# A change to a kernel

A Trainium2 kernel in raw Bass. Each change is traced through the code before it is run; then its result is given, and at the end why.

## The inputs

The reference program's inputs, by name, type and shape:

~~~text
L0_attn_x: float32 [1, 2048, 512]
L0_attn_ln1_g: float32 [512]
L0_attn_ln1_b: float32 [512]
L0_attn_ln2_g: float32 [512]
L0_attn_ln2_b: float32 [512]
L0_attn_tm_g: float32 [512]
L0_attn_tm_b: float32 [512]
L0_attn_time_decay: float32 [512]
L0_attn_time_first: float32 [512]
L0_attn_Wk: float32 [512, 512]
L0_attn_Wv: float32 [512, 512]
L0_attn_Wr: float32 [512, 512]
L0_attn_Wo: float32 [512, 512]
L0_attn_bo: float32 [512]
L0_attn_cm_g: float32 [512]
L0_attn_cm_b: float32 [512]
L0_attn_Wck: float32 [512, 2048]
L0_attn_Wcv: float32 [2048, 512]
L0_attn_Wcr: float32 [512, 512]
L0_ffn_gate_w: float32 [512, 32]
L0_ffn_e_bias: float32 [32]
L0_ffn_Wu: float32 [32, 512, 256]
L0_ffn_Wd: float32 [32, 256, 512]
L0_ffn_Wsu: float32 [512, 1024]
L0_ffn_Wsd: float32 [1024, 512]
~~~

## The kernel

This version passes the check below. Parts that the changes do not touch are left out, as marked.

~~~python
import concourse.bass as bass
from concourse import mybir
from contextlib import ExitStack
F = mybir.dt.float32
R = mybir.dt.float32r
HALF = mybir.dt.float16
I32 = mybir.dt.int32
U32 = mybir.dt.uint32
ALU = mybir.AluOpType
ACT = mybir.ActivationFunctionType
AX = mybir.AxisListType.X
P = 128
T, H = 2048, 512
NT = T // P
BT = 4
NB = NT // BT
BLK = BT * P
# ... lines 18 to 20 left out
SI = 1024
NSI = SI // P
# ... lines 23 to 25 left out
SLOT_TILES = T * TOPK // P + E
GROUP = 12
GROUP_MUL, GROUP_SHIFT = (1 << 17) // GROUP + 1, 17
PACK = 6
OWNER_BITS = 5
assert E == 1 << OWNER_BITS and SLOT_TILES % GROUP == 0 and GROUP % 4 == 0
assert all(n * GROUP_MUL >> GROUP_SHIFT == n // GROUP and n * GROUP_MUL < 1 << 24 for n in range(SLOT_TILES))
KB = 1024
SBUF0 = 16512
class Steps:
    def __init__(self, engine, sem, base=0):
        self.engine, self.sem, self.base, self.k = engine, sem, base, 0
    def do(self, instruction):
        self.k += 1
        instruction.then_inc(self.sem, 1)
        return self.k
    def sync(self, apart=False):
        (wait_apart if apart else type(self.engine).wait_ge)(self.engine, self.sem, self.base + self.k)
def wait_apart(engine, sem, value):
    engine.wait_ge(sem, value)
    engine.nop(nofuse=True)
def program(nc, a, out, scratch):
    ctx = ExitStack()
    sem_names = {}
    def sem(name):
        if name not in sem_names:
            sem_names[name] = ctx.enter_context(nc.semaphore(name))
        return sem_names[name]
    def at(name, shape, dt, kb):
        return nc.alloc_sbuf_tensor_at(name, shape, dt, offset=SBUF0 + int(kb * KB))
    with ctx:
        z_d = scratch("z_d", [T, H])
# ... lines 58 to 64 stand in the diff
        open_rows = shx_d[T - BLK:T].rearrange("(n p) (u d) -> p n u d", p=P, u=2)
        ident = at("ident", [P, P], F, 200.5)
        onesq = at("onesq", [P, P], F, 201)
        sbc = at("sbc", [P, H], F, 201.5)
        tf = at("tf", [P, C], F, 203.5)
        ages = at("ages", [P, NT], F, 203.5625)
        mean0 = at("mean0", [P, NT], F, 203.625)
        rstd0 = at("rstd0", [P, NT], F, 203.6875)
        zrow = at("zrow", [P, H], HALF, 203.75)
        nsc = at("nsc", [P, 16, BT], F, 204.75)
        nsci = at("nsci", [P, 2, BT], I32, 205)
        bns = at("bns", [P, BT, 6], F, 205.0625)
        bna = at("bna", [P, BT, 2], F, 205.1875)
        tri = at("tri", [P, P], HALF, 205.25)
        ones16 = at("ones16", [P, P], HALF, 205.5)
        wck = [[at(f"wck_{s}{q}", [P, C, BLK], R, 32 * n + 8 * q) for q in range(4)] for n, s in enumerate(("hi", "lo"))]
        wcr = [at(f"wcr_{s}", [P, C, H], R, 64 + 8 * n) for n, s in enumerate(("hi", "lo"))]
        g1b = at("g1b", [P, 2, H], F, 196.5)
        tdb = at("tdb", [P, H], F, 182)
        bob = at("bob", [P, H], F, 205.75)
        wo = at("wo", [P, C, H], F, 8)
        dec = at("dec", [P, 8, H], F, 16)
        pv = at("pv", [P, C, H], F, 16)
        tmp0 = at("tmp0", [P, BT, H], F, 24)
        xq = at("xq", [P, 8, H], F, 48)
        wv = at("wv", [P, C, H], F, 120)
        ages_row = at("ages_row", [P, T], F, 128)
        unused = at("unused", [P, T], F, 172.5)
        xs = at("xs", [P, C, BLK + 1], F, 186)
        mix = [[at(f"mix_{s}{n}", [P, C, BLK], R, kb) for s, kb in zip(("hi", "lo"), kbs)]
               for n, kbs in enumerate(((136, 144), (128, 172.5)))]
        wr = [at(f"wr_{s}", [P, C, H], R, kb) for s, kb in (("hi", 152.5), ("lo", 164.5))]
        wcv = [[at(f"wcv_{s}{n}", [P, C, H], R, kb) for s, kb in zip(("hi", "lo"), kbs)]
               for n, kbs in enumerate(((80, 88), (128, 172.5)))]
        mx = [at(f"mx{n}", [P, C, BLK], F, kb) for n, kb in enumerate((144, 172.5))]
        raws = {name: at(f"raw_{name}", [P, C, H], F, kb) for name, kb in (
# ... lines 101 to 103 left out
        zo = [at(f"zo{n}", [P, H], F, kb) for n, kb in enumerate((162.5, 194.5))]
        chain_f = at("chain_f", [P, 3, 12], F, 184)
        chain_i = at("chain_i", [P, 2, 12], I32, 184.25)
        tm_g, tm_b, decay, tf_g, om_g, tf_b, dsum, dwb, vm = (at(name, [P, C], F, 184.5 + n / 32) for n, name in enumerate(
# ... lines 108 to 110 left out
        bns0, bns1 = (at(name, [P, 4, 6], F, 185 + n / 4) for n, name in enumerate(("bns0", "bns1")))
        bna0, bna1 = (at(name, [P, 4, 2], F, 185.125 + n / 4) for n, name in enumerate(("bna0", "bna1")))
# ... lines 113 to 117 left out
        xcT = [at(f"xcT_{s}", [P, C, BLK + 1], R, 136 + 8.0625 * n) for n, s in enumerate(("hi", "lo"))]
        rc = at("rc", [P, BT, H], F, 152.5)
        ra = at("ra", [P, 2, BLK], F, 160.5)
        ksp = [at(f"ksp_{s}", [P, 2, BLK], R, 164.5 + 4 * n) for n, s in enumerate(("hi", "lo"))]
        hT = [at(f"hT_{c}", [P, 2, BLK], R, kb) for c, kb in enumerate((172.5, 176.5, 196, 186))]
# ... lines 123 to 128 left out
        wsu = [at(f"wsu_{s}", [P, C, SI], R, 16 * n) for n, s in enumerate(("hi", "lo"))]
        hT3 = at("hT3", [P, 2, C, BLK], R, 96)
        wsd = [at(f"wsd_{s}", [P, NSI, H], R, 32 + 16 * n) for n, s in enumerate(("hi", "lo"))]
# ... lines 132 to 134 left out
        big = [at(f"big{n}", [P, NT, E], F, kb) for n, kb in enumerate((186, 188, 190, 192, 196, 198))]
# ... lines 136 to 141 left out
        token = at("token", [P, NT], F, 181.375)
        four = at("four", [P, NT], F, 181.4375)
        before = at("before", [P, GROUPS, GROUPS], F, 181.5)
        top8 = at("top8", [P, NT, 8], F, 181.5625)
        ebias = at("ebias", [P, E], F, 200)
        small = at("small", [P, 8, NT * GROUPS], F, 182.1875)
        smi = at("smi", [P, 2, NT * GROUPS], I32, 184.1875)
        slot_i = at("slot_i", [P, TOPK, NT], I32, 184.6875)
        share = at("share", [P, NT, E], F, 158.5)
        ends_i = at("ends_i", [P, E], I32, 185.1875)
        owner_i = at("owner_i", [P, SLOT_TILES], I32, 185.3125)
        passes_i = at("passes_i", [P, 2], I32, 185.6875)
        rows_i = at("rows_i", [P, SLOT_TILES + GROUP], I32, 94.875)
        spare = at("spare", [P, SLOT_TILES], F, 207)
        hot_f = at("hot_f", [P, NT, SLOT_TILES], HALF, 194)
        WSLOTS = 8
        w8 = at("w8", [P, WSLOTS, C * EI + EI // P * H], F, 96)
        wu8, wd8 = w8[:, :, 0:C * EI], w8[:, :, C * EI:]
        XRING, YRING = 12, 6
        xg = [at(f"xg{n}", [P, H + E], F, 201 if n == XRING - 1 else 2.125 * (n % 6) + (185.75 if n < 6 else 80))
              for n in range(XRING)]
        xT4 = at("xT4", [P, 2, C * P], F, 180.5)
        a4 = at("a4", [P, 2, EI], F, 203.125)
        wus = [at(f"wus{n}", [P, C * EI], F, kb) for n, kb in enumerate((90.625, 160.5))]
        aT4 = at("aT4", [P, 2, 2, EI], R, 164.5)
        yo = [at(f"yo{n}", [P, H], F, kb) for n, kb in enumerate((172.5, 174.5, 176.5, 178.5, 198.5, 205.125))]
        wd_hi = [at(f"wd_hi{n}", [P, EI // P * H], R, kb) for n, kb in enumerate((72, 64, 168.5))]
        wd_lo = [at(f"wd_lo{n}", [P, EI // P * H], R, kb) for n, kb in enumerate((68, 76))]
# ... lines 170 to 177 stand in the diff
        def rsqrt_of(dve, st, v, y, half, magic, t):
            st.do(nc.vector.tensor_scalar(half, v.bitcast(I32), 1, None, ALU.logical_shift_right))
            st.sync()
            st.do(nc.vector.tensor_scalar(magic, half, -1.0, float(0x5F3759DF), ALU.mult, ALU.add))
            guess = magic.bitcast(F)
            for _ in range(3):
                st.sync()
                st.do(nc.vector.scalar_tensor_tensor(out=t, in0=guess, scalar=-0.5, in1=guess, op0=ALU.mult, op1=ALU.mult))
                st.sync()
                st.do(nc.vector.tensor_tensor(t, t, v, ALU.mult))
                st.sync()
                st.do(nc.vector.scalar_tensor_tensor(out=y, in0=t, scalar=1.5, in1=guess, op0=ALU.add, op1=ALU.mult))
                guess = y
            st.sync()
        def rsqrt(dve, st, v, y):
            rsqrt_of(dve, st, v, y, nsci[:, 0], nsci[:, 1], nsc[:, 15])
        STATS_STEPS = 2 * BT + 1
        def stats(dve, st, src, eps):
            for j in range(BT):
                st.do(nc.vector.bn_stats(bns[:, j], src[:, j]))
            st.sync(apart=True)
            for j in range(BT):
                st.do(nc.vector.bn_aggr(bna[:, j], bns[:, j]))
            st.sync()
            st.do(nc.vector.tensor_scalar(nsc[:, 1], bna[:, :, 1], eps, None, ALU.add))
            st.sync()
        SETS = ((0, 1), (2, 3, 4, 5), (6, 7, 8, 9), (10, 11, 12, 13), (14, 15))
        f1_flat = f1[:].rearrange("p a j d -> p (a j) d")
# ... lines 206 to 222 left out
        def dve_lo(dve, name):
            hi, lo = SPLITS[name]
            dve.wait_ge(sem("whi"), split_count(name))
            nc.vector.tensor_tensor(flat(lo), flat(raws[name]), flat(hi), ALU.subtract).then_inc(sem("wlo"), 1)
        def dve_params(dve, st):
# ... lines 228 to 231 left out
            st.do(nc.vector.tensor_tensor(om_g[:], tm_g[:], tf_g[:], ALU.subtract))
            st.do(nc.vector.tensor_copy(xs[:, :, 0:1], tf_b[:].unsqueeze(2)))
# ... lines 234 to 238 left out
        def dve_set(dve, st, g, middle=None):
# ... lines 240 to 243 left out
            for k, tile in enumerate(prev):
                st.do(nc.vector.bn_stats(bns1[:, k], xt(tile)))
            for k, tile in enumerate(cur):
                if tile == 1:
                    dve.wait_ge(sem("x1_in"), 16)
                elif tile % 2 == 0:
                    dve.wait_ge(sem(f"part_in{tile // 2}"), 16)
# ... lines 251 to 272 left out
            if cur:
# ... lines 274 to 276 left out
                for k, tile in enumerate(cur):
                    st.do(nc.vector.scalar_tensor_tensor(out=xt(tile), in0=xt(tile), scalar=bna0[:, k, 0:1],
                                                         in1=g1b[:, 0], op0=ALU.subtract, op1=ALU.mult))
# ... lines 280 to 282 left out
                for k, tile in enumerate(cur):
# ... lines 284 to 297 left out
        def pool_mix_lo(pool, b):
            hi, lo = mix[b % 2]
            for c in range(C):
                pool.wait_ge(sem("mixhi_in"), b * C + c + 1)
                nc.gpsimd.tensor_tensor(lo[:, c], mx[b % 2][:, c], hi[:, c], ALU.subtract).then_inc(sem("mixlo_in"), 1)
# ... lines 303 to 367 left out
        def stage1_scalar(act):
            for n, v in enumerate(("ln1_g", "ln1_b")):
# ... lines 370 to 428 left out
        def stage1_gpsimd(pool):
            nc.gpsimd.iota(ages[:], [[-P, NT]], base=T - 1, channel_multiplier=-1,
                           allow_small_or_imprecise_dtypes=True).then_inc(sem("ages_in"), 1)
            nc.gpsimd.iota(ages_row[:], [[1, T]], base=0, channel_multiplier=0,
# ... lines 433 to 435 left out
            nc.gpsimd.memset(zrow[:], 0.0).then_inc(sem("cst"), 1)
# ... lines 437 to 475 left out
        def pe_beta(pe):
            pe.wait_ge(sem("wv_in"), 16)
            pe.wait_ge(sem("pt_in"), 16 * 4)
            for h in range(C):
                for c in range(C):
                    i = nc.tensor.matmul(bank[7][:, h * P:(h + 1) * P], wv[:, c, h * P:(h + 1) * P],
                                         tm_b[:, c:c + 1].to_broadcast([P, P]),
# ... lines 483 to 526 left out
        def split_product(dst, lhs, rhs, n):
            parts = [(0, 0), (0, 1), (1, 0)]
            for c in range(n):
                for k, (l, r) in enumerate(parts):
# ... lines 531 to 541 left out
        def sp_raw(sp, name, rows):
            sp.dma_start(raws[name][:], rows).then_inc(sem(raw_loaded(name)[0]), 16)
        def sp_x(sp, n):
            sp.dma_start((f1_flat if n < 4 else xq[:])[:, 2 * (n % 4):2 * (n % 4) + 2], x_pairs[n]).then_inc(sem(f"part_in{n}"), 16)
# ... lines 546 to 558 left out
        def stage1_sync(sp):
# ... lines 560 to 563 left out
            for name, credit in (("u_in", 4), ("h_st", 16), ("kc_free", 2), ("klo_in", 2), ("vc_done", 2),
# ... lines 565 to 582 left out
            for n, v in enumerate(("ln2_g", "ln2_b", "cm_g", "cm_b")):
# ... lines 584 to 605 left out
        def xx(b, j):
            return f1[:, bass.ds(b & 1, 1), j].rearrange("p a d -> p (a d)")
        def dve_front_x(dve, b, x0=tmp):
            st = Steps(dve, sem("front_dve"), b * FRONT - (0 if isinstance(b, int) and b == 0 else BT))
            wait_apart(dve, sem("x2_in"), 32 if isinstance(b, int) else 16 * b + 16)
            if not isinstance(b, int):
                wait_apart(dve, sem("ht_st"), 16 * C * (b - 1) + 16)
                wait_apart(dve, sem("lg_in"), b - 1)
            for j in range(BT):
                st.do(nc.vector.tensor_scalar(x0[:, j], xx(b, j), mean0[:, bass.ds(b * BT + j, 1)],
                                              rstd0[:, bass.ds(b * BT + j, 1)], ALU.subtract, ALU.mult))
            return st
        def dve_front(dve, b, st=None, x0=tmp, before=()):
            if st is None:
                st = dve_front_x(dve, b)
            opening = isinstance(b, int) and b == 0
# ... lines 622 to 635 left out
            for n in (0, 2):
# ... lines 637 to 641 left out
                for j in range(BT):
                    st.do(nc.vector.scalar_tensor_tensor(out=to[:, j], in0=src[:, j], scalar=bna[:, j, 0:1],
                                                         in1=g2b[:, n], op0=ALU.subtract, op1=ALU.mult))
# ... lines 645 to 653 left out
        def dve_lo_xc(dve, b, first=False):
            for c in range(C):
                dve.wait_ge(sem("hiT_in"), b * C + c + 1)
                nc.vector.tensor_tensor(xcT[1][:, c, 1:BLK + 1], bank[TURNED[-1][c] if first else 6 + c % 2][:], xcT[0][:, c, 1:BLK + 1],
                                        ALU.subtract).then_inc(sem("loT_in"), 1)
# ... lines 659 to 663 left out
        def dve_tail_b(dve, b):
# ... lines 665 to 669 left out
            stats(dve, st, f1[:, bass.ds(b & 1, 1)].rearrange("p a j d -> p (a j) d"), EPS_OUT)
            rsqrt(dve, st, nsc[:, 1], nsc[:, 2])
            for j in range(BT):
                nc.vector.tensor_scalar(hb[:, j], xx(b, j), bna[:, j, 0:1], nsc[:, 2, j:j + 1],
                                        ALU.subtract, ALU.mult).then_inc(sem("h_in"), 1)
            dve.wait_ge(sem("h_in"), b * BT + BT)
            assert st.k == TAIL, (st.k, TAIL)
        def dve_lo_h(dve, b):
            for c in range(C):
                dve.wait_ge(sem("hiTH_in"), b * C + c + 1)
                nc.vector.tensor_tensor(hT[c][:, 1], bank[6 + c % 2][:], hT[c][:, 0],
                                        ALU.subtract).then_inc(sem("loTH_in"), 1)
        def stage2_vector(dve, front):
# ... lines 683 to 692 left out
            nc.vector.tensor_tensor(gw[:, :, 1], gwf[:], gw[:, :, 0], ALU.subtract).then_inc(sem("gwlo"), 1)
# ... lines 694 to 737 left out
        def act_inner_up(act, n, i, kc):
            act.wait_ge(sem("kc_in"), n + 1)
            act.wait_ge(sem("klo_in"), n + 1)
            nc.scalar.activation(ra[:, i % 2], bank[kc + i % 2][:], ACT.Relu).then_inc(sem("kc_free"), 1)
            act.wait_ge(sem("kc_free"), n + 3)
            nc.scalar.activation(ra[:, i % 2], ra[:, i % 2], ACT.Square).then_inc(sem("sq"), 1)
        def act_inner_hi(act, n, i):
            act.wait_ge(sem("sq"), n + 1)
            act.wait_ge(sem("vc_done"), n + 1)
            nc.scalar.activation(ksp[0][:, i % 2], ra[:, i % 2], ACT.Copy).then_inc(sem("khi_in"), 1)
# ... lines 748 to 758 left out
        def act_router_behind(act, b, i):
# ... lines 760 to 762 left out
            if i == TH_AT + 2:
                wait_apart(act, sem("tsc_in"), b + 1)
                nc.scalar.activation(scores[:, bass.ds(b * BT, BT)].rearrange("p j e -> p (j e)"), bank[6][:, 0:BT * E],
                                     ACT.Sigmoid).then_inc(sem("sc_in"), 1)
        EARLY = {0: "wcv2", 1: "wck1", 2: "wck2", 3: "wck3", 5: "wcv3"}
        def act_block2(act, b, first=False, last=False):
# ... lines 769 to 779 left out
        def stage2_scalar(act):
# ... lines 781 to 784 left out
            act_block2(act, NB - 1, last=True)
        def pool_inner(pool, n, i):
            pool.wait_ge(sem("khi_in"), n + 1)
            nc.gpsimd.tensor_tensor(ksp[1][:, i % 2], ra[:, i % 2], ksp[0][:, i % 2],
                                    ALU.subtract).then_inc(sem("klo_in"), 1)
        def stage2_gpsimd(pool):
            with pool.Fori(0, NB) as b:
                for i in range(NCI):
                    pool_inner(pool, b * NCI + i, i)
# ... lines 794 to 797 left out
        def pe_inner_down(pe, n, i, last, rhs, to=0, rows=range(BT)):
            pe.wait_ge(sem("klo_in"), n + 3)
            for j in rows:
                for k, (l, r) in enumerate(((0, 0), (0, 1), (1, 0))):
                    m = nc.tensor.matmul(bank[to + j][:], ksp[l][:, i % 2, j * P:(j + 1) * P], rhs(r),
                                         start=i == 0 and k == 0, stop=i == last and k == 2)
                if to and i == last:
                    m.then_inc(sem("sum3"), 1)
            if not (to and i == last) and rows[-1] == BT - 1:
# ... lines 807 to 849 left out
        def pe_turn_xc(pe, b, c):
            opening = isinstance(b, int) and b == 0
            rows = tmp0 if opening else f2
# ... lines 853 to 859 left out
            for j in range(BT):
                m = nc.tensor.transpose(to[:, j * P:(j + 1) * P], rows[:, j, c * P:(c + 1) * P], ident[:])
            m.then_inc(sem("trT_in"), 1)
        def pe_block2(pe, b, first=False, last=False):
# ... lines 864 to 871 left out
            def down(i, rows=range(BT)):
# ... lines 873 to 875 left out
                pe_inner_down(pe, b * NCI + i, i, NCI - 1, lambda s: vring[:, i % 4, s * H:(s + 1) * H], rows=rows)
# ... lines 877 to 882 left out
            for i in (NCI - 2, NCI - 1):
                if not last:
# ... lines 885 to 888 left out
        def stage2_tensor(pe):
# ... lines 890 to 894 left out
            pe_block2(pe, NB - 1, last=True)
        hT_rows = hT_d.rearrange("b p s c t -> b c p s t")
        def sp_tail2(sp, b):
            wait_apart(sp, sem("xp_in"), b * BT + BT)
            sp.dma_start(xp_rows[bass.ds(b, 1)].rearrange("a p j d -> p (a j) d"),
                         f1[:, bass.ds(b & 1, 1)].rearrange("p a j d -> p (a j) d")).then_inc(sem("xp_st"), 16)
            wait_apart(sp, sem("h_in"), b * BT + BT)
            sp.dma_start(h_rows[bass.ds(b, 1)].rearrange("a p j d -> p (a j) d"), hb[:]).then_inc(sem("h_st"), 16)
        def sp_hT(sp, b):
            for c in range(C):
                wait_apart(sp, sem("loTH_in"), 8 + b * C + c + 1)
                sp.dma_start(hT_rows[bass.ds(b, 1), c].rearrange("a p s t -> p (a s) t"),
                             hT[c][:].bitcast(F)).then_inc(sem("ht_st"), 16)
        def sp_block2(sp, b, first=False, last=False):
# ... lines 909 to 915 left out
            if not last:
# ... lines 917 to 919 left out
                sp.dma_start(f2[:], z_rows[bass.ds(b + 1, 1)].rearrange("a p j d -> p (a j) d")).then_inc(sem("zl_in"), 16)
            for i in range(4):
                ring(i)
            if not first:
                sp_tail2(sp, b - 1)
                if not last:
                    wait_apart(sp, sem("xp_st"), 16 * b)
                    sp.dma_start(f1[:, bass.ds((b + 1) & 1, 1)].rearrange("p a j d -> p (a j) d"),
                                 x_rows[bass.ds(b + 1, 1)].rearrange("a p j d -> p (a j) d")).then_inc(sem("x2_in"), 16)
# ... lines 929 to 940 left out
        def stage2_sync(sp):
# ... lines 942 to 945 left out
            sp_block2(sp, NB - 1, last=True)
        N3 = NB * NCI
        def pe_block3(pe, b, router=False, between={}):
            pe.wait_ge(sem("hb_in"), 16 * b + 16)
            def down(i, rows=range(BT)):
# ... lines 951 to 956 left out
                pe_inner_down(pe, N3 + b * NSI + i, i, NSI - 1, lambda s: wsd[s][:, i], rows=rows)
            rhs = lambda s, c: hTb[:, bass.ds(b & 1, 1), s, c].rearrange("p a t -> p (a t)")
            def up(i):
                pe.wait_ge(sem(f"wsu_lo{i // 4}"), i % 4 // 2 + 1)
                pe_inner_up(pe, N3 + b * NSI + i, i, wsu, rhs)
            for i in range(NSI):
                pe_inner(pe, NB - 1, i, N3 + b * NSI + i, up, down, router, NB * BT)
# ... lines 964 to 967 left out
            down(NSI - 2)
            down(NSI - 1)
# ... lines 970 to 997 left out
        def lo3(engine, ops, *parts):
            for which, k in parts:
                engine.wait_ge(sem("w3hi"), ORDER3.index((which, k)) + 1)
                hi, src = part3(0, which, k)
                ops.tensor_tensor(part3(1, which, k)[0], src, hi, ALU.subtract).then_inc(sem(f"ws{which}_lo{k // 2}"), 1)
        LATE3 = {2: 4, 3: 5, 4: 6, 5: 7}
        def act_block3(act, b, router=False, last=False):
            for i in range(NSI):
                act_inner(act, N3 + b * NSI + i, i, NB - 1 if router else None)
# ... lines 1007 to 1010 left out
            if not last:
                act_rows3(act, b, router)
        def act_rows3(act, b, router=False):
            act.wait_ge(sem("vc_done"), 2 + N3 + (b + 1) * NSI)
# ... lines 1015 to 1019 left out
        def stage3_scalar(act):
# ... lines 1021 to 1023 left out
            act_block3(act, 2, last=True)
        def pool_numbers(pool):
# ... lines 1026 to 1030 left out
            nc.gpsimd.iota(spare[:], [[0, SLOT_TILES // 2], [P, 2]], base=T + 1, channel_multiplier=1,
# ... lines 1032 to 1036 left out
        def pool_block3(pool, b, first=False, last=False):
            for i in range(NSI):
                pool_inner(pool, N3 + b * NSI + i, i)
# ... lines 1040 to 1043 left out
                if last and i == NSI - 2:
                    first_gathers(pool, 0, 3)
            if last:
                first_gathers(pool, 3, XRING - 3)
        def stage3_gpsimd(pool):
            pool_block3(pool, 0, first=True)
            pool_block3(pool, 1)
            pool_block3(pool, NB - 2, last=True)
# ... lines 1052 to 1061 left out
        wu_rows = a["L0_ffn_Wu"].rearrange("e (c p) i -> e p c i", p=P)
        wd_rows = a["L0_ffn_Wd"].rearrange("e (c p) i -> e p c i", p=P)
        def load_up(sp, e, s):
            sp.dma_start(wu8[:, s].rearrange("p (c n) -> p c n", c=C),
                         wu_rows[bass.ds(e, 1)].rearrange("a p c i -> p (a c) i")).then_inc(sem(f"w4_in{s % 4}"), 16)
        def load_down(sp, e, s):
            sp.dma_start(wd8[:, s].rearrange("p (c n) -> p c n", n=H),
                         wd_rows[bass.ds(e, 1)].rearrange("a p c i -> p (a c) i")).then_inc(sem(f"w4_in{s % 4}"), 16)
        def load(sp, e, s):
            load_up(sp, e, s)
            load_down(sp, e, s)
        def landed(sp, r, s):
            wait_apart(sp, sem(f"w4_in{s}"), 32 * r + 32)
            sp.sem_inc(sem("win"), 1)
        def first_experts(sp):
            sp.wait_ge(sem("wsu_lo1"), 2)
            sp.wait_ge(sem("wsd_lo1"), 2)
            sp.wait_ge(sem("lg_in"), NB)
            sp.wait_ge(sem("xp_st"), 16 * NB)
            for s in range(4):
                load(sp, s, s)
        def second_experts(sp):
            for s in range(4):
                landed(sp, 0, s)
            for s in range(4, WSLOTS - 1):
                load(sp, s, s)
        def eighth_expert(sp):
            sp.wait_ge(sem("rows_in"), 1)
            sp.wait_ge(sem("share_st"), 16)
# ... lines 1091 to 1096 stand in the diff
            sp.wait_ge(sem("ht_st"), 16 * C + 16)
            sp.wait_ge(sem("rcp_in"), NB * BT)
            sp_hTb(sp, 0)
            sp_raw3(sp, 2)
            sp_tail2(sp, NB - 1)
            sp_raw3(sp, 3)
            sp_hT(sp, NB - 1)
            sp.wait_ge(sem("hb_in"), 16)
            sp.wait_ge(sem("vc_done"), 2 + N3)
            sp_hTb(sp, 1)
            for n in range(BT):
                for u in range(2):
                    sp.dma_start(open_rows[:, n, u], zrow[:].bitcast(F)).then_inc(sem("spare_st"), 16)
            for b in range(NB - 1):
                if b == 0:
                    sp.wait_ge(sem("kc_in"), N3 + NSI)
                    sp.wait_ge(sem("hb_in"), 16 * 2)
                    sp_hTb(sp, 2)
                if b == 1:
                    first_experts(sp)
                    sp.wait_ge(sem("share_in"), 1)
                    sp.wait_ge(sem("h_st"), 16 * NB + 16)
                    sp.dma_start(share_rows, share[:]).then_inc(sem("share_st"), 16)
                    second_experts(sp)
                if b == 2:
                    eighth_expert(sp)
                sp.wait_ge(sem("sh_in"), (b + 1) * BT)
                sp.dma_start(shx_rows[b], so[:]).then_inc(sem("bs_st"), 16)
        def routing_vector(dve):
# ... lines 1126 to 1136 left out
            per_tile = lambda m: m.unsqueeze(2).to_broadcast([P, NT, E])
            tt(sfc, sc, ebias[:].unsqueeze(1).to_broadcast([P, NT, E]), ALU.add)
# ... lines 1139 to 1152 left out
            other, own = gs.unsqueeze(2).to_broadcast(shape4), gs.unsqueeze(3).to_broadcast(shape4)
# ... lines 1154 to 1158 left out
            tt(eq4, eq4, before[:].unsqueeze(1).to_broadcast(shape4), ALU.mult)
# ... lines 1160 to 1163 left out
            tt(g8, g8, small[:, 1].unsqueeze(2).to_broadcast([P, NT * GROUPS, 8]), ALU.mult)
# ... lines 1165 to 1171 left out
            ones_row = onesq[:, 0:1].to_broadcast([P, NT * E])
# ... lines 1173 to 1177 left out
            tt(room, small[:, 3, 0:NT], room, ALU.subtract)
# ... lines 1179 to 1192 left out
            tt(wb, wb, per_tile(four[:]), ALU.subtract)
# ... lines 1194 to 1210 left out
            tt(first, ends, tiles_of, ALU.subtract)
# ... lines 1212 to 1214 left out
            tt(wc, wc, first.unsqueeze(1).to_broadcast([P, NT, E]), ALU.add)
# ... lines 1216 to 1226 left out
            for k in range(TOPK):
# ... lines 1228 to 1230 left out
                st.do(v.tensor_tensor(hot_p[:, k % 2], iota_p[:].unsqueeze(1).to_broadcast([P, NT, P]),
                                      col(r).unsqueeze(2).to_broadcast([P, NT, P]), ALU.is_equal))
                shape_q = [P, NT, SLOT_TILES]
                run(v.tensor_tensor(hot_f[:], iota_q[:].unsqueeze(1).to_broadcast(shape_q),
                                    col(q).unsqueeze(2).to_broadcast(shape_q), ALU.is_equal))
                v.tensor_tensor(hot_q[:, k % 2], hot_f[:], token[:].unsqueeze(2).to_broadcast(shape_q),
                                ALU.mult).then_inc(sem("hot_in"), 1)
                dve.wait_ge(sem("hot_in"), k + 1)
            for m in range(SLOT_TILES // E):
                sh = [P, E, E]
                run(v.tensor_tensor(cmp4[:], ends.unsqueeze(1).to_broadcast(sh),
                                    iota_q[:, m * E:(m + 1) * E].unsqueeze(2).to_broadcast(sh), ALU.is_le))
# ... lines 1243 to 1260 left out
            filled, row = (small[:, n:n + 2].rearrange("p a b -> p (a b)")[:, 0:SLOT_TILES] for n in (0, 2))
            run(v.tensor_copy(filled, bank[6][:, 0:SLOT_TILES]))
            run(v.scalar_tensor_tensor(out=row, in0=filled, scalar=0.0, in1=spare[:], op0=ALU.is_equal, op1=ALU.mult))
            run(v.scalar_tensor_tensor(out=row, in0=filled, scalar=-1.0, in1=row, op0=ALU.add, op1=ALU.add))
            st.do(v.memset(rows_i[:, SLOT_TILES:], 0))
            st.sync()
            v.tensor_copy(rows_i[:, 0:SLOT_TILES], row).then_inc(sem("rows_in"), 1)
            for s in range(XRING):
                if s == 6:
                    dve.wait_ge(sem("kc_in"), N3 + 2 * NSI)
                v.memset(xg[s][:], 0.0).then_inc(sem("xg_zero"), 1)
        N4 = N3 + (NB - 1) * NSI
        def passes_of(engine):
            return engine.value_load(passes_i[0:1, 0:1], min_val=E // GROUP - 1, max_val=PASSES - 1)
        PASSES = SLOT_TILES // GROUP
        def owners(engine, g, n=GROUP):
            for k in range(n):
                if k % PACK == 0:
                    word = engine.value_load(owner_i[0:1, bass.ds(g + k, 1)], min_val=0,
                                             max_val=(1 << OWNER_BITS * PACK) - 1)
                yield k, (word >> OWNER_BITS * (k % PACK)) & E - 1
        def owners_apart(engine, g, n):
            for k in range(n):
                j = k % (PACK - 2)
                if j == 0:
                    word = engine.value_load(owner_i[0:1, bass.ds(g + k - 2, 1)], min_val=0,
# ... lines 1287 to 1292 left out
        def slot_of(ring, e):
            return ring[:, bass.ds(e & WSLOTS - 1, 1)].rearrange("p a n -> p (a n)")
        def wd_parts(t):
            return wd_hi[(t + 1) % 3][:], wd_lo[t % 2][:]
        def up3(pe, i):
            pe_inner_up(pe, N4 + i, i, wsu, lambda s, c: hT3[:, s, c], kc=6)
        def down3(pe, i):
            pe_inner_down(pe, N4 + i, i, NSI - 1, lambda s: wsd[s][:, i], to=2)
        def stage4_tensor(pe, down2):
            def tin(i, t, u):
                s = t % XRING
                pe.wait_ge(sem(f"xg_in{s}"), x_count(i, t))
                pe.wait_ge(sem("xt4"), GROUP * i + t + 1)
# ... lines 1306 to 1325 left out
            def step(i, t, more=True):
                g, u = GROUP * i + t, t % 2
                up(g, u)
                if more:
                    tin(i, t + 2, u)
                down(g - 2, u, t - 2)
            down2(NSI - 2)
            pe.wait_ge(sem("owner_in"), 1)
            passes = passes_of(pe)
            pe.wait_ge(sem("rows_in"), 1)
            tin(0, 0, 0)
            tin(0, 1, 1)
            down2(NSI - 1)
            pe.wait_ge(sem("kc_free"), N4 + 2)
            up(0, 0)
            tin(0, 2, 0)
            up(1, 1)
            tin(0, 3, 1)
            pe.wait_ge(sem("sh_in"), (NB - 1) * BT)
            with pe.Fori(0, PASSES - 1) as i, pe.If(i < passes):
                for k in range(GROUP):
                    step(i, 2 + k)
            n = GROUP - 2
            for k in range(n):
                step(passes, 2 + k, more=k < n - 2)
            final = GROUP * passes + GROUP - 1
            pe.wait_ge(sem("hb_in"), 16 * (NB - 1 + PIECES))
            up3(pe, 0)
            down(final - 1, 0, GROUP - 2)
            up3(pe, 1)
            down(final, 1, GROUP - 1)
            for i in range(2, NSI):
                up3(pe, i)
# ... lines 1359 to 1364 stand in the diff
                act.wait_ge(sem("u4"), g + 1)
                nc.scalar.activation(xT4[:, u], bank[6 + u][:], ACT.Copy).then_inc(sem("xt4"), 1)
            def relu(g, u):
                act.wait_ge(sem("u4"), g + 3)
                act.wait_ge(sem("al4"), g + 1)
                nc.scalar.activation(a4[:, u], bank[4 + u][:, 0:EI], ACT.Relu).then_inc(sem("r4"), 1)
            def a_hi(g, u):
                act.wait_ge(sem("s4"), g + 1)
                act.wait_ge(sem("d4"), g + 1)
                nc.scalar.activation(aT4[:, u, 0], a4[:, u], ACT.Copy).then_inc(sem("ah4"), 1)
            def w_hi(g, t, e):
                if not (isinstance(g, int) and g < 3):
                    act.wait_ge(sem("d4"), g)
                wait_apart(act, sem("win"), e + 1)
                nc.scalar.activation(wd_parts(t)[0], slot_of(wd8, e), ACT.Copy).then_inc(sem("wh4"), 1)
            def take_y(i, t, u, e, first=False):
# ... lines 1381 to 1387 stand in the diff
                g, u = GROUP * i + t, t % 2
                relu(g, u)
                if more:
                    x_in(g + 2, u)
                a_hi(g - 1, 1 - u)
                w_hi(g, t, e)
                take_y(i, t - 2, u, before, first)
            act.wait_ge(sem("owner_in"), 1)
            passes = passes_of(act)
            early = first_owners(act, YRING + 2)
            act.wait_ge(sem("kc_in"), N4)
            w_hi(0, 0, early[0])
# ... lines 1400 to 1406 stand in the diff
            w_hi(1, 1, early[1])
            relu(1, 1)
            x_in(3, 1)
            act.wait_ge(sem("bs_st"), 16 * NB)
            for t in range(2, YRING + 2):
                step(0, t, early[t - 2], early[t], first=True)
            with act.Fori(0, PASSES - 1) as i, act.If(i < passes):
                for k, before, e in owners_apart(act, GROUP * i + YRING + 2, GROUP):
                    step(i, YRING + 2 + k, before, e)
            n = GROUP - YRING - 2
            for k, before, e in owners_apart(act, GROUP * passes + YRING + 2, n + 2):
                t = YRING + 2 + k
                if k < n:
                    step(passes, t, before, e, more=k < n - 2)
                else:
                    if k == n:
                        a_hi(GROUP * passes + GROUP - 1, 1)
                    act_inner_up(act, N4 + k - n, k - n, kc=6)
                    take_y(passes, t - 2, t % 2, before)
                    act_inner_hi(act, N4 + k - n, k - n)
        def stage4_vector(dve):
            def w_copy(t, e):
                wait_apart(dve, sem("win"), e + 1)
                nc.vector.tensor_copy(wus[t % 2][:], slot_of(wu8, e)).then_inc(sem("wc4"), 1)
            def square4(g, u):
                dve.wait_ge(sem("r4"), g + 3)
                nc.vector.tensor_tensor(a4[:, u], a4[:, u], a4[:, u], ALU.mult).then_inc(sem("s4"), 1)
            def a_lo(g, u):
                dve.wait_ge(sem("ah4"), g + 1)
                nc.vector.tensor_tensor(aT4[:, u, 1], a4[:, u], aT4[:, u, 0], ALU.subtract).then_inc(sem("al4"), 1)
            def w_lo(g, t, e):
                hi, lo = wd_parts(t)
                dve.wait_ge(sem("d4"), g + 1)
                dve.wait_ge(sem("wh4"), g + 1)
                nc.vector.tensor_tensor(lo, slot_of(wd8, e), hi, ALU.subtract).then_inc(sem("wl4"), 1)
            def step(g, t, e, ahead, more=True):
                square4(g, t % 2)
                if more:
                    w_copy(t, ahead)
                a_lo(g - 1, 1 - t % 2)
                w_lo(g, t, e)
            dve.wait_ge(sem("owner_in"), 1)
            passes = passes_of(dve)
            early = first_owners(dve, 4)
            w_copy(0, early[0])
            w_lo(0, 0, early[0])
            dve.wait_ge(sem("klo_in"), N4 + 2)
            w_copy(1, early[1])
            square4(0, 0)
            w_copy(2, early[2])
            square4(1, 1)
            w_copy(3, early[3])
            a_lo(0, 0)
            w_lo(1, 1, early[1])
            with dve.Fori(0, PASSES - 1) as i, dve.If(i < passes):
                for k, e, ahead in owners_apart(dve, GROUP * i + 4, GROUP):
                    step(GROUP * i + 2 + k, 2 + k, e, ahead)
            rest, n = GROUP * passes, GROUP - 2
# ... lines 1465 to 1470 stand in the diff
                                    in_offset=bass.IndirectOffsetOnAxis(ap=row.bitcast(U32), axis=0),
                                    bounds_check=T - 1, oob_is_err=False).then_inc(sem(f"xg_in{t % XRING}"), 16)
        def first_gathers(pool, first, n):
            if first == 0:
                pool.wait_ge(sem("rows_in"), 1)
                pool.wait_ge(sem("h_st"), 16 * NB + 16)
                pool.wait_ge(sem("share_st"), 16)
            for t in range(first, first + n):
                pool.wait_ge(sem("xg_zero"), t + 1)
                gather(pool, t, rows_i[:, t:t + 1])
        def stage4_gpsimd(pool):
# ... lines 1482 to 1491 stand in the diff
                nc.gpsimd.tensor_copy(tile[:, at:at + n], rows_i[:, bass.ds(first, n)]).then_inc(sem(name), 1)
            def landed_rows(i, first):
                for s in range(first, first + HALF_PASS):
                    wait_apart(pool, sem(f"xg_in{s}"), x_count(i, s))
            def first_pass():
                for k in range(GROUP):
                    add_rows(0, k, rows_i[:, k:k + 1])
                    gather(pool, k, rows_i[:, GROUP + k:GROUP + k + 1])
                    if k == HALF_PASS:
                        for n in range(2):
                            copy_rows(idc, "idc_in", HALF_PASS * n, HALF_PASS, 2 * GROUP + HALF_PASS * n)
                            copy_rows(idy, "idy_in", HALF_PASS * n, HALF_PASS, GROUP + HALF_PASS * n)
            def whole_pass(i, last=False):
                for k in range(GROUP):
                    if k in (0, HALF_PASS):
                        if not last:
                            wait_apart(pool, sem("idc_in"), 2 * i + k // HALF_PASS)
                        wait_apart(pool, sem("idy_in"), 2 * i + k // HALF_PASS)
                    if k == 3:
                        copy_rows(idy, "idy_in", HALF_PASS, HALF_PASS, GROUP * i + HALF_PASS)
                        if not last:
                            landed_rows(i, HALF_PASS)
                            copy_rows(idc, "idc_in", HALF_PASS, HALF_PASS, GROUP * i + GROUP + HALF_PASS)
                    if k == 9 and not last:
# ... lines 1516 to 1528 stand in the diff
            with pool.Fori(1, PASSES - 1) as i, pool.If(i < passes):
                whole_pass(i)
            whole_pass(passes, last=True)
        def stage4_sync(sp):
            sp.wait_ge(sem("owner_in"), 1)
            with sp.Fori(1, E // WSLOTS) as r:
                for s in range(WSLOTS):
                    end = sp.value_load(ends_i[0:1, bass.ds(WSLOTS * r + s - WSLOTS, 1)], min_val=1, max_val=SLOT_TILES)
                    wait_apart(sp, sem("u4"), end + 2)
                    landed(sp, 2 * r + s // 4 - 1, s % 4)
                    load_up(sp, WSLOTS * r + s, s)
                    wait_apart(sp, sem("d4"), end + 2)
                    load_down(sp, WSLOTS * r + s, s)
            for s in range(4):
                landed(sp, E // 4 - 1, s)
            end = sp.value_load(ends_i[0:1, E - WSLOTS + 1:E - WSLOTS + 2], min_val=1, max_val=SLOT_TILES)
            for n in range(PIECES):
                wait_apart(sp, sem("d4"), end + 2 + 2 * n)
                s, c = n // 2, slice(n % 2 * 2, n % 2 * 2 + 2)
                sp.dma_start(hT3[:, s, c].bitcast(F), hT_d[NB - 1][:, s, c]).then_inc(sem("hb_in"), 16)
        part_rows = lambda m: m[0:T - BLK].rearrange("(p n r) d -> p n (r d)", p=P, n=PARTS)
# ... lines 1550 to 1557 stand in the diff
            for n in range(PARTS):
                sp.wait_ge(sem("o5"), n + 1)
                sp.dma_start(part_rows(out[0])[:, n], last[0][:, n]).then_inc(sem("o_st"), 16)
            for j in range(BT):
                sp.wait_ge(sem("o5"), PARTS + 1 + j + 1)
                sp.dma_start(rest_rows(out[0])[:, j], rest[0][:, j]).then_inc(sem("o_st"), 16)
# ... lines 1564 to 1572 stand in the diff
                dve.wait_ge(sem("sum3"), j + 1)
                nc.vector.tensor_tensor(rest[0][:, j], rest[0][:, j], bank[2 + j][:], ALU.add).then_inc(sem("o5"), 1)
        def stage5_scalar(act):
# ... lines 1576 to 1582 stand in the diff
            stage1_sync(sp)
            stage2_sync(sp)
            stage3_sync(sp)
            stage4_sync(sp)
            stage5_sync(sp)
        @block.gpsimd
        def _(pool):
            stage1_gpsimd(pool)
            stage2_gpsimd(pool)
            stage3_gpsimd(pool)
            stage4_gpsimd(pool)
            stage5_gpsimd(pool)
        @block.scalar
        def _(act):
            stage1_scalar(act)
            stage2_scalar(act)
            stage3_scalar(act)
            stage4_scalar(act)
            stage5_scalar(act)
        @block.vector
        def _(dve):
            front = stage1_vector(dve)
            stage2_vector(dve, front)
            routing_vector(dve)
            stage4_vector(dve)
            stage5_vector(dve)
        @block.tensor
        def _(pe):
            stage1_tensor(pe)
# ... lines 1612 to 1614 left out
def kernel(**inputs):
# ... lines 1616 to 1625 left out
    out = nc.dram_tensor("out", (1, T, H), _mybir.dt.float32, kind="ExternalOutput").ap()
# ... lines 1627 to 1629 left out
~~~

## The check

Each version is built for the chip and then run in the instruction-level simulator with its race detector on. The run must end, and the outputs must be finite and agree with the reference within bounds. A version can fail by a data race, a semaphore race, a deadlock, NaN or inf, wrong values, a read of memory that it has not written, or a refusal by the build. The simulator fills memory that was never written with NaN and refuses most reads of bytes that still belong to an earlier tile.

## Change 1, to the kernel above

~~~diff
--- before.py
+++ after.py
@@ -58,7 +58,8 @@
         wcv_d = scratch("wcv_d", [NCI, P, 2 * H])
         h_d = scratch("h_d", [T, H + E])
         hT_d = scratch("hT_d", [NB, P, 2, C, BLK])
-        res_d, shx_d = (scratch(name, [T + 2 * P, H]) for name in ("res_d", "shx_d"))
+        SUMS = 3
+        res_d, shx_d, add_d = sums = [scratch(name, [T + 2 * P, H]) for name in ("res_d", "shx_d", "add_d")]
         z_rows, xp_rows, h_rows = (m.rearrange("(b j p) d -> b p j d", j=BT, p=P) for m in (z_d, res_d[0:T], h_d[:, 0:H]))
         share_rows = h_d[:, H:H + E].rearrange("(n p) e -> p n e", p=P)
         shx_rows = shx_d[0:T].rearrange("(b j p) d -> b p j d", j=BT, p=P)
@@ -170,8 +171,8 @@
         idc = at("idc", [P, GROUP], I32, 94.625)
         idy = at("idy", [P, GROUP], I32, 94.75)
         PARTS = 6
-        last = [at(f"last{n}", [P, PARTS, 2 * H], F, kb) for n, kb in enumerate((112, 136))]
-        rest = [at(f"rest{n}", [P, BT, H], F, kb) for n, kb in enumerate((64, 72))]
+        last = [at(f"last{n}", [P, PARTS, 2 * H], F, kb) for n, kb in enumerate((112, 136, 172.5))]
+        rest = [at(f"rest{n}", [P, BT, H], F, kb) for n, kb in enumerate((64, 72, 80))]
         bank = [ctx.enter_context(nc.psum_tensor(f"bank{i}", [P, 512], F)) for i in range(8)]
         block = ctx.enter_context(nc.Block())
         RSQRT_STEPS = 2 + 9
@@ -1091,6 +1092,8 @@
             load(sp, WSLOTS - 1, WSLOTS - 1)
         def stage3_sync(sp):
             sp.dma_start(ebias[:], a["L0_ffn_e_bias"].partition_broadcast(P)).then_inc(sem("eb_in"), 16)
+            zero = zrow[:].bitcast(F).unsqueeze(1).to_broadcast([P, 2 * NT, H // 2])
+            sp.dma_start(add_d[0:T].rearrange("(p n) (u d) -> p (n u) d", p=P, u=2), zero).then_inc(sem("spare_st"), 16)
             sp.wait_ge(sem("trT_in"), NB * C)
             sp_raw3(sp, 0)
             sp_raw3(sp, 1)
@@ -1359,6 +1362,8 @@
                 down3(pe, i - 2)
             down3(pe, NSI - 2)
             down3(pe, NSI - 1)
+        def scattered(i, k):
+            return 16 * GROUP // SUMS * i + 16 * (k // SUMS)
         def stage4_scalar(act):
             def x_in(g, u):
                 act.wait_ge(sem("t4"), g + 1)
@@ -1381,7 +1386,7 @@
                 g = GROUP * i + t
                 act.wait_ge(sem("d4"), g + 3)
                 if not first:
-                    act.wait_ge(sem(f"y_st{u}"), (g - u) * 8 - 8 * YRING + 16)
+                    act.wait_ge(sem(f"y_st{t % SUMS}"), scattered(i, t - YRING) + 16)
                 nc.scalar.activation(yo[t % YRING][:], bank[u][:], ACT.Copy,
                                      scale=xg[t % XRING][:, bass.ds(H + e, 1)]).then_inc(sem("y4"), 1)
             def step(i, t, before, e, more=True, first=False):
@@ -1400,7 +1405,7 @@
             x_in(0, 0)
             x_in(1, 1)
             act_rows3(act, NB - 2)
-            act.wait_ge(sem("spare_st"), 16 * 2 * BT)
+            act.wait_ge(sem("spare_st"), 16 * 2 * BT + 16)
             relu(0, 0)
             x_in(2, 0)
             a_hi(0, 0)
@@ -1465,6 +1470,10 @@
             for k, e, ahead in owners_apart(dve, rest + 4, n):
                 step(rest + 2 + k, 2 + k, e, ahead, more=k < n - 2)
             a_lo(rest + GROUP - 1, 1)
+            for i in range(2):
+                dve.wait_ge(sem("khi_in"), N4 + i + 1)
+                nc.vector.tensor_tensor(ksp[1][:, i % 2], ra[:, i % 2], ksp[0][:, i % 2],
+                                        ALU.subtract).then_inc(sem("klo_in"), 1)
         HALF_PASS, PIECES = GROUP // 2, 4
         def gather(pool, t, row):
             pool.indirect_dma_start(out=xg[t % XRING][:], out_offset=None, in_=h_d,
@@ -1482,10 +1491,10 @@
             def add_rows(i, k, row):
                 g = GROUP * i + k
                 wait_apart(pool, sem("y4"), g + 3)
-                u = k % 2
-                if not isinstance(g, int) or g > 1:
-                    wait_apart(pool, sem(f"y_st{u}"), (g - u) * 8)
-                pool.indirect_dma_start(out=(res_d, shx_d)[u], out_offset=bass.IndirectOffsetOnAxis(ap=row.bitcast(U32), axis=0),
+                u = k % SUMS
+                if not isinstance(g, int) or g >= SUMS:
+                    wait_apart(pool, sem(f"y_st{u}"), scattered(i, k))
+                pool.indirect_dma_start(out=sums[u], out_offset=bass.IndirectOffsetOnAxis(ap=row.bitcast(U32), axis=0),
                                         in_=yo[k % YRING][:], in_offset=None, bounds_check=T - 1, oob_is_err=False,
                                         compute_op=ALU.add).then_inc(sem(f"y_st{u}"), 16)
             def copy_rows(tile, name, at, n, first):
@@ -1516,13 +1525,11 @@
                         copy_rows(idy, "idy_in", 0, HALF_PASS, GROUP * i + GROUP)
                         landed_rows(i + 1, 0)
                         copy_rows(idc, "idc_in", 0, HALF_PASS, GROUP * i + 2 * GROUP)
-                    if last and k == GROUP - 1:
-                        pool_inner(pool, N4, 0)
                     add_rows(i, k, idy[:, k:k + 1])
                     if not last:
                         gather(pool, k, idc[:, k:k + 1])
             passes = passes_of(pool)
-            pool.wait_ge(sem("spare_st"), 16 * 2 * BT)
+            pool.wait_ge(sem("spare_st"), 16 * 2 * BT + 16)
             pool.wait_ge(sem("bs_st"), 16 * NB)
             pool.wait_ge(sem("xp_st"), 16 * NB)
             first_pass()
@@ -1550,8 +1557,8 @@
         rest_rows = lambda m: m[T - BLK:T].rearrange("(j p) d -> p j d", p=P)
         def stage5_sync(sp):
             passes = passes_of(sp)
-            for u, rows in enumerate((res_d, shx_d)):
-                wait_apart(sp, sem(f"y_st{u}"), 8 * GROUP * passes + 8 * GROUP)
+            for u, rows in enumerate(sums):
+                wait_apart(sp, sem(f"y_st{u}"), scattered(passes, GROUP))
                 for n in range(PARTS):
                     sp.dma_start(last[u][:, n], part_rows(rows)[:, n]).then_inc(sem(f"part_in{n}"), 16)
                 sp.dma_start(rest[u][:], rest_rows(rows)).then_inc(sem(f"part_in{PARTS}"), 16)
@@ -1564,9 +1571,13 @@
             sp.wait_ge(sem("o_st"), 16 * (PARTS + BT))
         def stage5_vector(dve):
             for n in range(PARTS):
-                dve.wait_ge(sem(f"part_in{n}"), 16 + 32)
+                dve.wait_ge(sem(f"part_in{n}"), 16 + 16 * SUMS)
+                nc.vector.tensor_tensor(last[1][:, n], last[1][:, n], last[2][:, n], ALU.add).then_inc(sem("s5"), 1)
+                dve.wait_ge(sem("s5"), n + 1)
                 nc.vector.tensor_tensor(last[0][:, n], last[0][:, n], last[1][:, n], ALU.add).then_inc(sem("o5"), 1)
-            dve.wait_ge(sem(f"part_in{PARTS}"), 16 + 32)
+            dve.wait_ge(sem(f"part_in{PARTS}"), 16 + 16 * SUMS)
+            nc.vector.tensor_tensor(rest[1][:], rest[1][:], rest[2][:], ALU.add).then_inc(sem("s5"), 1)
+            dve.wait_ge(sem("s5"), PARTS + 1)
             nc.vector.tensor_tensor(rest[0][:], rest[0][:], rest[1][:], ALU.add).then_inc(sem("o5"), 1)
             dve.wait_ge(sem("o5"), PARTS + 1)
             for j in range(BT):
@@ -1576,7 +1587,8 @@
             for i in range(2, NSI):
                 act_inner(act, N4 + i, i, kc=6)
         def stage5_gpsimd(pool):
-            for i in range(1, NSI):
+            pool.wait_ge(sem("klo_in"), 2 + N4 + 2)
+            for i in range(2, NSI):
                 pool_inner(pool, N4 + i, i)
         @block.sync
         def _(sp):
~~~

### Trace

1. Hunks in order.
 - Scratch: adds `add_d`, `SUMS = 3` and the list `sums`.
 - SBUF: adds `last[2]` at 172.5 KB and `rest[2]` at 80 KB.
 - `stage3_sync`: one new zeroing DMA from `zrow` to `add_d[0:T]`, `spare_st` +16.
 - `scattered(i, k)` is defined; `take_y` waits on `y_st{t % SUMS}`; ACT waits `spare_st` at +16 more.
 - `stage4_vector`: two `ksp[1]` subtractions at the end, on `klo_in`.
 - `add_rows`: three targets, `y_st0..2`.
 - `whole_pass` loses `pool_inner(pool, N4, 0)`; pool's `spare_st` wait rises.
 - `stage5_sync`: loops over three sums.
 - `stage5_vector`: `part_in` goals 16+48, extra adds with `s5`.
 - `stage5_gpsimd`: starts at i=2 behind `klo_in` 2+N4+2.

2. Zeroing DMA. Destination `(p n) (u d) -> p (n u) d`: p=128, n=16, u=2 gives [128, 32, 256]. Source `zrow` bitcast is [128, 256], broadcast to [128, 32, 256]. The shapes agree, and a repeated source is allowed. Does anything overwrite `zrow` (203.75 to 204.75 KB) while it is read? `a4` at 203.125 KB does, through `relu(0, 0)`, which stands behind `act.wait_ge(sem("spare_st"), 16 * 2 * BT + 16)` = 144. The increments are 8·16 + 16 = 144, so that wait means every one landed. Pool waits for the same 144 before its first add into `add_d`. The `zrow` memset belongs to stage 1; by this point SP has passed stage 2, whose results depend on pool's later work. The exact `cst` wait is left out. Closed on printed lines.

3. `scattered(i, k)` = 64·i + 16·(k // 3). In a pass each sum receives four tiles, 64 increments. `add_rows(0, 3)` waits `y_st0` ≥ 16, which is tile 0; `add_rows(2, 7)` waits `y_st1` ≥ 128 + 32, that is eight adds plus k=1 and k=4; `add_rows(passes, 11)` waits `y_st2` ≥ 64·passes + 48. Each add therefore follows the previous add on its own tensor, as the Trainium skill's DMA page demands for accumulating DMAs on the same bytes. `take_y(0, 6)` waits `y_st0` ≥ 16 for the freeing of `yo[0]`, and `take_y(i, 17)` waits `y_st2` ≥ 64i + 64 for k=11. Since 6 and 12 are multiples of 3, the index is the same semaphore. The counts hold.

4. `klo_in` handover. `act_inner_up` needs n+1, `pe_inner_down` needs n+3, and DVE's earlier `klo_in` wait at N4+2 shows that pool's last stage 3 increment has already been seen. DVE then makes N4+3 and N4+4, each behind `khi_in`; pool resumes only at `2 + N4 + 2` = N4+4. Is there a cycle? `khi_in` N4+2 needs `take_y` of the last tile, which needs `down(final)`, issued before any `down3`. No cycle shows. `ksp[1]` slot 0 (168.5 to 170.5 KB) overlays `wd_hi[2]`, used by tile 10; `act_inner_hi(N4)` follows `take_y` of tile 10 with its `d4` wait, so the overwrite is ordered.

5. Stage 5 adds. `s5` reaches 1 through 7 in order; both operands are [128, 1024] or [128, 4, 512] in SBUF. The goals 16 + 48 = 64 equal all increments of three loads over the old 16. Whether the name `s5` exists in unprinted lines cannot be seen; the printed ones do not use it.

6. `last[2]` covers 172.5 to 196.5 KB: `yo0..3`, `xT4`, `owner_i`, `passes_i`, most of `xg0..5`. It is loaded after waits on `y_st0`, `y_st1` and `y_st2` at their ends, hence after every scatter, and so after every `take_y`. `passes_of(sp)` is read before. `rest[2]` at 80 to 88 KB overlays `xg6..9`, by then idle for the same reason. These close.

7. The first two loads need the same check, because the meaning of the semaphores moved. SP runs:
`wait_apart(sp, sem(f"y_st{u}"), scattered(passes, GROUP))`, goal 64·passes + 64. For u=0 the last tile of the final pass with k % 3 = 0 is k=9; for u=1 it is k=10; for u=2 it is k=11. Before the change, u=0 ended with k=10 and u=1 with k=11. So the load of `last[0]` and `rest[0]` now starts after tile 9, while tiles 10 and 11 may still run.

8. What lives under `rest[0]`? Its shape is [128, 4, 512] fp32, 8 KB, at 64 to 72 KB. `wd_hi` is at 72, 64, 168.5 and `wd_lo` at 68, 76, each 4 KB (EI//P·H·4 = 2·512·4). By `wd_parts(t)`, tile 10 uses `wd_hi[11 % 3]` = `wd_hi[2]` and `wd_lo[0]`, at 68 to 72 KB. That is the upper half of `rest[0]`. `w_lo(10)` on DVE writes it and `down(final - 1, 0, GROUP - 2)` on PE reads it. Does completion of tile 9's scatter come after that read? Tile 9's chain is `down(9)`, `take_y` of 9, `y4`, add, `y_st0`. On PE, `up3(0)` and `down(final - 1)` come after `down(9)`. ACT's `take_y` of tile 9 stands inside `step(passes, 11)` and waits `d4` for tile 9 and `y_st0` for tile 3. Nothing in that chain waits for `down(10)`.

9. Could another SP wait close it? In `stage4_sync` the last waits are `d4` at `end + 2 + 2 * n` for expert E-7, whose end lies well before the final tiles; they say nothing about tile 10 of the last pass. `stage5_sync` has no other printed wait ahead of the `rest[0]` DMA. It stays open.

10. Same test for u=1. `rest[1]` is 72 to 80 KB, holding `wd_hi[0]` (tile 11: 12 % 3 = 0) and `wd_lo[1]` (tile 11). It is loaded after `y_st1`, that is tile 10, while `down(final, 1, GROUP - 1)` reads both. Tile 10's `take_y` and scatter do not wait for tile 11's down product. A second unordered overwrite. Likewise `last[1]` (136 to 160 KB) reaches ring slot 7 of `w8` at 152 KB, which `w_lo(11)` reads if the final tile belongs to the last expert; `a_lo(10)` precedes `w_lo(11)` on DVE, so tile 10's path does not order it.

11. Weighing. The counts, the zero fill, the `klo_in` handover and the third buffers hold. The `rest[0]` and `rest[1]` loads are the fault: with three sums, the first two semaphores end at tiles 9 and 10, yet the buffers overlay weights of tiles 10 and 11. No wait orders DMA write and PE read, whatever the schedule, so a detector should report it before any wrong value is compared. Forecast: a data race in SBUF at the tail.

Verdict before the run: it fails with a data race (chance of passing: 5 in 100).

### Result

The version failed with a data race.

~~~text
RaceCondition: Single-core race (core 0)
WRITE(rest0_218) without proper synchronization with prior op READ(wd_lo0_211) which is PE instruction #4418, but this WRITE is only synchronized with PE instructions through #4404. The current op is SDMA packets on HWDGE queue of SP (qSPDynamicHW) engines 0,1,2,3,4,5,6,7,8,9,10,11,12,13,14,15 (#245 on engine 0).
Prior Instruction I-10141 :  PE Matmult out=[dt.float32@bank0_set:[[512, 128], [1, 512]]] in=[dt.float32r@wd_lo0_211_set:[[1024, 128], [1, 512]], dt.float32r@aT4_201_set:[[1024, 128], [1, 128]]] start_tensor_calc=False stop_tensor_calc=False tile_size=(128, 128) tile_position=(0, 0) 
Current Instruction I-1035 :  SP DMACopy out=[dt.float32@rest0_218_set:[[2048, 128], [512, 4], [1, 512]]] in=[dt.float32@res_d_set+786432:[[512, 128], [65536, 4], [1, 512]]] queue=qSPDynamicHW mode=Copy oob_is_err=True cce_op=AluOpType.bypass single_packet=False ant_dge_precooked=True  update:S[part_in6]+=16
~~~

## Trying a fix

Steps 8 and 10 found this fault. The message's WRITE is the SP load of `rest[0]` from `res_d`, and its prior READ of `wd_lo0` is PE #4418, with synchronization only through #4404. All three final `y_st` counts must precede the first load, which also covers `rest[1]` and `last[1]`.

~~~diff
--- before.py
+++ after.py
@@ -1558,6 +1558,7 @@
         def stage5_sync(sp):
             passes = passes_of(sp)
+            for u in range(SUMS):
+                wait_apart(sp, sem(f"y_st{u}"), scattered(passes, GROUP))
             for u, rows in enumerate(sums):
-                wait_apart(sp, sem(f"y_st{u}"), scattered(passes, GROUP))
                 for n in range(PARTS):
                     sp.dma_start(last[u][:, n], part_rows(rows)[:, n]).then_inc(sem(f"part_in{n}"), 16)
~~~

The final `y_st2` count includes tile 11's scatter, which follows `y4`, the last `d4` and `down(final, 1, GROUP - 1)`. PE order puts tile 10's product earlier, so every load follows the weight reads. No scatter waits for stage 5, so no cycle appears, and no count or address changes. The remaining risk is a fault behind the first: the overlays of `last[2]` and `rest[2]`, the `klo_in` handover or an unprinted use of `s5`. Chance of passing: 88 in 100.

The patched version passed the check.

The run confirms that the patched version passes; it was not run on a chip. The patch cures the race but orders more than shown necessary. "All three final `y_st` counts must precede the first load" is too strong: `rest[0]` needs only tile 10's product, covered by `y_st1`, and no printed line shows that `last[0]` needs `y_st2`. Its loads now also wait for the scatters of tiles 10 and 11. `rest[1]` and `last[1]` were mended too, untested alone.

## Why change 1 failed

With two sums, `y_st0` ended at tile 10 and `y_st1` at tile 11, so each load waited for the tile whose weights it overwrote. Three sums move those ends one tile earlier. A load must follow the last use, read or write, of the bytes it overwrites.

The rule comes from the code's waits and overlays, and the runs bear it out. A chip could suffer too (not run): the Trainium skill's architecture page calls unsynced concurrent access to one memory a real hazard, and overwritten weights would give wrong sums.

The trace in hindsight. Steps 7 and 8 decided it, and both hold.

Step 9 leaned on a guess: that expert E-7's end "lies well before the final tiles" depends on routing that is not printed. SP waits up to `end + 2 + 2 * n` with n=3, so a short tail could come close. The message settles it for this run.

Step 10's extra overlaps, `rest[1]` over tile 11's weights and `last[1]` over `w8`, are not named by the message. The patched version orders both behind tile 11's scatter. Step 5 left the name `s5` to unprinted lines; the pass shows no clash there in this run.

To carry over. When a change redistributes work over more completion semaphores, recompute which last item each one now covers, and test every load behind it against the buffers still used by the items after that one.
